# A change to a kernel

A Trainium2 kernel in raw Bass. Each change is traced through the code before it is run; then its result is given, and at the end why.

## The inputs

From the reference program:

~~~python
kernel_name = 'mk_perceiver_d1_seqx_r2_b2b66c'
~~~

The reference program's inputs, by name, type and shape:

~~~text
x: float32 [1, 256, 512]
ctx_1024: float32 [1, 25088, 512]
L0_xattn_Wq: float32 [512, 512]
L0_xattn_Wk: float32 [512, 512]
L0_xattn_Wv: float32 [512, 512]
L0_xattn_Wo: float32 [512, 512]
L0_attn_Wqk: float32 [512, 1024]
L0_attn_bqk: float32 [1024]
L0_attn_Wv: float32 [512, 512]
L0_attn_bv: float32 [512]
L0_attn_Wn: float32 [512, 16]
L0_attn_bn: float32 [16]
L0_attn_Wo: float32 [512, 512]
L0_attn_bo: float32 [512]
L0_ffn_w1_w: float32 [2048, 512]
L0_ffn_w1_s: float32 [2048]
L0_ffn_w2_w: float32 [2048, 512]
L0_ffn_w2_s: float32 [2048]
L0_ffn_h1_w: float32 [2048, 2048]
L0_ffn_h1_s: float32 [2048]
L0_ffn_h2_w: float32 [2048, 2048]
L0_ffn_h2_s: float32 [2048]
L0_ffn_w3_w: float32 [512, 2048]
L0_ffn_w3_s: float32 [512]
~~~

## The kernel

This version passes the check below. Parts that the changes do not touch are left out, as marked.

~~~python
from contextlib import ExitStack
import numpy as np
import concourse.bass as bass
from concourse import mybir
F32 = mybir.dt.float32
F32R = mybir.dt.float32r
I32 = mybir.dt.int32
BF16 = mybir.dt.bfloat16
ALU = mybir.AluOpType
ACT = mybir.ActivationFunctionType
P = 128
L = 256
E = 512
S = 25088
H = 16
D = E // H
HID = 2048
KE = E // P
KH = HID // P
LT = L // P
HG = P // D
G = H // HG
CH = 512
NC = S // CH
TC = CH // P
HE = E // 2
HS = CH // 2
# ... lines 28 to 30 left out
def f32(ap):
    return ap.bitcast(F32)
class Chain:
    def __init__(self, engine, sem):
        self.engine, self.sem, self.n = engine, sem, 0
    def add(self, instruction):
# ... lines 37 to 41 left out
class Layernorm:
# ... lines 43 to 52 left out
    def inverse(self, a):
        self.dve.wait_ge(self.sd_ready, self.done + a + 1)
        self.chain.wait(self.chain.add(self.nc.vector.reciprocal(self.mv[:, a, 3:4], self.mv[:, a, 2:3])))
    def normalised(self, a, at, xn_ready):
        mv = self.mv
        self.nc.vector.tensor_scalar(self.xn[:, a, at], self.x[:, a, at], mv[:, a, 0:1], mv[:, a, 3:4],
                                     ALU.subtract, ALU.mult).then_inc(xn_ready, 1)
# ... lines 60 to 70 left out
def cross_attention(nc, x, ctxT, wqT, wkT, wvT, woT, wqk, wv, bv, wo, w_all, biases, keep):
    ident, x1, qst, next_weights = keep["ident"], keep["x1"], keep["rows"][0], keep["weights"][1]
    with ExitStack() as stack:
        def sb(name, shape, dt=F32):
            return stack.enter_context(nc.sbuf_tensor(name, shape, dt))
        sem, block = keep["sem"], keep["block"]
# ... lines 77 to 81 left out
        xc = sb("x_combos", [P, 7, 2, 2, HS], F32R)
        gap("before_more_weights", 16)
        more_w = sb("more_weights", [P, 7, 2, 2, HE], F32R)
        wk, wv_c = [first_w[:, i] for i in range(7)], [more_w[:, i] for i in range(7)]
        raw, tmp = sb("ctx_raw", [P, KE, CH]), sb("x_sum", [P, 2, HS])
        gap("before_k_stack", 48)
        kst, kst_f32 = keep["two_types"](stack, "k_stack", [P, 2, 2, HG, 2, HS])
        parts_r, parts = keep["two_types"](stack, "parts", [P, 4, 2, HS])
        kc, vt = parts[:, 0:3], parts[:, 3]
        kr_hi, kr_lo = sb("k_rows_hi", [P, 2, 2, HS], F32R), sb("k_rows_lo", [P, 2, 2, HS], F32R)
        v_r, v = keep["two_types"](stack, "v", [P, 2, TC, E])
        probs = sb("probs", [P, RING_U, HG * L])
# ... lines 94 to 100 stand in the diff
        wq_raw = as_rows(probs[:, 6:8, :])
        x_sb = probs[:, 4, :].rearrange("p (a n) -> p a n", a=LT)
        xn = probs[:, 5, :].rearrange("p (a n) -> p a n", a=LT)
        spare = kst_f32[:, 1, :, :, :, :].rearrange("p i j r n -> p (i j r n)")
        wk_sum = spare[:, 0:2048].rearrange("p (i k n) -> p i k n", i=4, k=2)
        xnT = spare[:, 2048:3072].rearrange("p (k l) -> p k l", k=KE)
        wv_sum = probs[:, 4:6, :].rearrange("p a b -> p (a b)").rearrange("p (i k n) -> p i k n", i=4, k=2)
        qr_hi, qr_lo = (parts_r[:, 2 * b:2 * b + 2, :, :].rearrange("p a r n -> p (a r n)") for b in range(2))
        def as_groups(rows):
            return f32(rows).rearrange("p (g l) -> p g l", g=G)
        w21 = v_r[:, 1, :, :].rearrange("p a n -> p (a n)").rearrange("p (w k b n) -> p w k b n", w=2, k=2, b=2)
        sc = [stack.enter_context(nc.psum_tensor(f"sc{i}", [P, HG * L], F32)) for i in range(2)]
        kp = stack.enter_context(nc.psum_tensor("kp", [P, CH], F32))
        vp = stack.enter_context(nc.psum_tensor("vp", [P, E], F32))
        acc = stack.enter_context(nc.psum_tensor("acc", [P, G, L], F32))
        k2, v2 = (p[:].rearrange("p (r n) -> p r n", r=2) for p in (kp, vp))
        k0 = (k2, sc[0][:, 0:CH].rearrange("p (r n) -> p r n", r=2), k2, k2)
        x_loaded, wq_loaded, wo_loaded = sem("x_loaded"), sem("wq_loaded"), sem("wox_loaded")
        wv_loaded, ctx_loaded = [sem(f"wv_loaded{i}") for i in range(2)], sem("ctx_loaded")
        wk_loaded, ctx0_loaded = [sem(f"wk_loaded{i}") for i in range(3)], [sem(f"ctx0_loaded{i}") for i in range(3)]
# ... lines 121 to 124 left out
        xn1_ready, xn1T_made, xn1T_ready = sem("xn1_ready"), sem("xn1T_made"), sem("xn1T_ready")
        bv_loaded, v1_made, v1_ready = sem("bv_loaded"), sem("v1_made"), sem("v1_ready")
# ... lines 127 to 129 left out
        x_step, x_hi, x_ready = sem("x_step"), sem("x_hi"), sem("x_ready")
        k_made, kt_saved, k11_hi, k11_lo = sem("k_made"), sem("kt_saved"), sem("k11_hi"), sem("k11_lo")
# ... lines 132 to 134 left out
        x0_hi, x0_ready = sem("x0_hi"), sem("x0_ready")
        k0_made, v0_made, v0_saved = sem("k0_made"), sem("v0_made"), sem("v0_saved")
        v_made, vt_saved, v11_saved, v_sum = sem("v_made"), sem("vt_saved"), sem("v11_saved"), sem("v_sum")
# ... lines 138 to 147 stand in the diff
            return w[:, 2 * j:2 * j + 2, HE * i:HE * (i + 1)]
        FIRST_W, COMBOS = ((0, 0), (0, 1), (1, 0), (1, 1)), (6, 3, 4, 7)
        def w_part(w, w_of, lower_left, s, n):
# ... lines 151 to 165 left out
        BY_HALF = [(t, g) for half, groups in enumerate(((0, 1, 2, 3), (2, 3, 0, 1))) for pair in (groups[:2], groups[2:])
                   for t in (2 * half, 2 * half + 1) for g in pair]
        GROUPS_DONE = (2, 3, 0, 1)
        N = TC * G
        PLACE = (4, 5, 2, 3, 6, 7, 8, 0, 1)
        def unit_of(par, n):
# ... lines 172 to 177 stand in the diff
            return before + 1 - N * (1 - par)
        SUMS = {3: ("t", 3), 4: ("t", 2), 5: ("t", 1), 6: (2, 2), 7: (3, 3)}
        K_PART = {"t": 0, 1: 0, 2: 2, 3: 1}
        LOOPED = (NC - 5) // 2 * 2
        assert LOOPED == UNITS and UNIT == TC * PIECE
        def chunks(engine, one):
            def flags(c):
                return c == 0, c + 1 < NC, c + 2 < NC, False
# ... lines 186 to 192 left out
        def _(sp):
            for j in range(2):
                sp.dma_start(quarter(wk_raw, 0, j), quarter(wkT, 0, j)).then_inc(wk_loaded[j], 16)
            sp.dma_start(wk_raw[:, :, HE:E], wkT[:, :, HE:E]).then_inc(wk_loaded[2], 16)
            sp.dma_start(wv_raw[:, :, 0:HE], wvT[:, :, 0:HE]).then_inc(wv_loaded[0], 16)
            sp.dma_start(x_sb, x_rows).then_inc(x_loaded, 16)
            sp.dma_start(wv_raw[:, :, HE:E], wvT[:, :, HE:E]).then_inc(wv_loaded[1], 16)
            sp.dma_start(raw[:, :, HS:CH], ctxT[0][:, :, HS:CH]).then_inc(ctx0_loaded[2], 16)
            sp.dma_start(wq_raw, wqT).then_inc(wq_loaded, 16)
            def stack_rows(m, q, free=False):
                i, half = QUADRANT[q]
                to, at = f32(kst[:, half, i, :, :, :]), q % 2
# ... lines 205 to 208 left out
                for j in range(HG):
                    sp.dma_start(to[0:D, j, :, :], f32(kr_hi[D * j:D * (j + 1), at, :, :])).then_inc(hi_moved[q], 16)
# ... lines 211 to 214 left out
                for j in range(HG):
                    sp.dma_start(to[D:2 * D, j, :, :], f32(kr_lo[D * j:D * (j + 1), at, :, :])).then_inc(lo_moved[q], 16)
                if q == 2 and free:
                    sp.wait_ge(scores_ready, m * (TC * G))
                sp.wait_ge(hi_moved[q], m * MOVED + MOVED)
                sp.dma_start(to[2 * D:3 * D], to[0:D]).then_inc(hi_twice[q], 16)
            def stack_queries():
                to = f32(qst[:, :, :, :])
                sp.wait_ge(q_hi, 1)
                for j in range(HG):
                    sp.dma_start(to[0:D, j, :, :], as_groups(qr_hi)[D * j:D * (j + 1)]).then_inc(q_moved, 16)
                sp.wait_ge(q_moved, MOVED)
                sp.dma_start(to[D:2 * D], to[0:D]).then_inc(q_stacked, 16)
# ... lines 228 to 233 left out
            sp.dma_start(x1[:], x_rows).then_inc(x_loaded, 16)
            wn, bqk, bn = biases
            sp.dma_start(keep["wn"][:], wn).then_inc(keep["bias_loaded"], 16)
            sp.dma_start(keep["bqk"][:], bqk).then_inc(keep["bias_loaded"], 16)
# ... lines 238 to 254 stand in the diff
            nc.gpsimd.memset(keep["eps"][:], EPS).then_inc(one_ready, 1)
            nc.gpsimd.memset(keep["one"][:, 0:1], 1.0).then_inc(one_ready, 1)
            nc.gpsimd.memset(zeros[:], 0.0).then_inc(zeros_ready, 1)
# ... lines 258 to 263 left out
        def _(act):
            for k in range(2):
                nc.scalar.dma_start(quarter(raw, 0, k), quarter(ctxT[0], 0, k)).then_inc(ctx0_loaded[k], 16)
            act.wait_ge(one_ready, 2)
            table(nc, keep, ACT.Sqrt)
            def queries_from(a):
                act.wait_ge(xnT_made, a + 1)
                nc.scalar.activation(xnT[:, :, a * P:(a + 1) * P], sc[1][:, a * E:(a + 1) * E].rearrange(
                    "p (k l) -> p k l", k=KE), ACT.Copy).then_inc(xnT_ready, 1)
            def sigmoid(c, par, n, at, first):
                t, g = at
                act.wait_ge(scores_ready, c * (TC * G) + (n + 1))
# ... lines 276 to 281 left out
                nc.scalar.activation(probs[:, place(par, n), :], sc[g % 2][:], ACT.Sigmoid).then_inc(probs_ready, 1)
            def k_part(m):
                act.wait_ge(k_made, (m - 1) * 7 + 1)
                nc.scalar.activation(kc[:, 0, :, :], k2, ACT.Copy).then_inc(kt_saved, 1)
            def v_part(m):
                act.wait_ge(v_made, (m - 1) * 7 + 1)
                nc.scalar.activation(vt[:], v2, ACT.Copy).then_inc(vt_saved, 1)
            def k_first(m, first=False):
                act.wait_ge(k_made, (m - 1) * 7 + 2)
                if not first:
                    act.wait_ge(hi_moved[2], m * MOVED)
                nc.scalar.activation(kr_hi[:, 0, :, :], k2, ACT.Copy).then_inc(k11_hi, 1)
            def v_first(m, par):
                act.wait_ge(v_made, (m - 1) * 7 + 2)
                nc.scalar.activation(v_at(par, 0), v2, ACT.Copy).then_inc(v11_saved, 1)
            def wk_round(n):
# ... lines 298 to 301 left out
                source, to = w_part(wk_raw, wk, 0, wk_sum, n)
                nc.scalar.activation(to[:, :, 0, :], source, ACT.Copy).then_inc(wk_hi, 1)
            def wv_round(n):
# ... lines 305 to 308 left out
                source, to = w_part(wv_raw, wv_c, 1, wv_sum, n)
                nc.scalar.activation(to[:, :, 0, :], source, ACT.Copy).then_inc(wv_hi, 1)
            def x0_round(n):
                act.wait_ge(ctx0_loaded[n - 1 if n <= 2 else 2], 16)
                source, to = x0_part(n)
# ... lines 314 to 343 left out
            nc.scalar.dma_start(raw[:], ctxT[1]).then_inc(ctx_loaded, 16)
# ... lines 345 to 350 left out
            nc.scalar.activation(qr_hi, sc[0][:], ACT.Copy, scale=SCALE).then_inc(q_hi, 1)
            to = f32(qst[:, :, :, :])
            k0_part(2)
            act.wait_ge(q_lo, 1)
            for j in range(HG):
                nc.scalar.dma_start(to[2 * D:3 * D, j, :, :], as_groups(qr_lo)[D * j:D * (j + 1)]).then_inc(q_stacked, 16)
# ... lines 357 to 359 left out
            def one(c, par, first, k_next, split_next, looped):
# ... lines 361 to 365 left out
                keys_ahead = k_next and not split_next
                saved = (0, 3) if par == 0 and not first else (1, 3)
                for n, at in enumerate(BY_HALF):
                    sigmoid(c, par, n, at, first)
                    if k_next and n == saved[0]:
                        k_part(m)
                        if not keys_ahead:
                            v_part(m)
                    elif k_next and n == saved[1]:
                        k_first(m)
                        if keys_ahead:
                            v_part(m)
                        else:
                            v_first(m, 1 - par)
# ... lines 380 to 387 stand in the diff
            chunks(act, one)
            table(nc, keep, ACT.Sqrt)
            for a in range(LT):
                root(nc, act, keep, mv, var_ready, sd_ready, LT, a)
# ... lines 392 to 399 stand in the diff
            norm = Layernorm(nc, dve, x_sb, xn, stats, mv, own, var_ready, sd_ready, 0)
            def x_sums(n, i):
                b11, b12, b21, b22 = (quarter(raw, j, k) for k in range(2) for j in range(2))
                if i == 3:
                    nc.vector.tensor_tensor(b11, b12, b11, ALU.subtract).then_inc(x_step, 1)
                    dve.wait_ge(x_step, n * 4 + 1)
                    nc.vector.tensor_tensor(tmp[:], b22, b11, ALU.subtract).then_inc(x_step, 1)
                    dve.wait_ge(x_step, n * 4 + 2)
                elif i == 4:
                    nc.vector.tensor_tensor(b12, b22, b12, ALU.subtract).then_inc(x_step, 1)
                    dve.wait_ge(x_step, n * 4 + 3)
                elif i == 5:
                    nc.vector.tensor_tensor(tmp[:], b21, tmp[:], ALU.subtract).then_inc(x_step, 1)
                    dve.wait_ge(x_step, n * 4 + 4)
            def x_rest(n, i):
                dve.wait_ge(x_hi, n * 7 + i)
                nc.vector.tensor_tensor(xc[:, i - 1, :, 1, :], x_source(raw, i), f32(xc[:, i - 1, :, 0, :]),
                                        ALU.subtract).then_inc(x_ready, 1)
            def x_combo(m, i, first=False):
# ... lines 419 to 421 left out
                if not first:
                    dve.wait_ge(v_made, (m - 2) * 7 + i)
# ... lines 424 to 427 left out
                nc.vector.tensor_copy(xc[:, i - 1, :, 0, :], x_source(raw, i)).then_inc(x_hi, 1)
                x_rest(m - 1, i)
            def wk_rest(n):
                dve.wait_ge(wk_hi, n)
                source, to = w_part(wk_raw, wk, 0, wk_sum, n)
                nc.vector.tensor_tensor(to[:, :, 1, :], source, f32(to[:, :, 0, :]), ALU.subtract).then_inc(wk_ready, 1)
            def wv_rest(n):
                dve.wait_ge(wv_hi, n)
                source, to = w_part(wv_raw, wv_c, 1, wv_sum, n)
                nc.vector.tensor_tensor(to[:, :, 1, :], source, f32(to[:, :, 0, :]), ALU.subtract).then_inc(wv_ready, 1)
            def w_sum(w, s, n, summed):
                if n == 1:
                    nc.vector.tensor_tensor(s[:, 0], quarter(w, 1, 0), quarter(w, 1, 1), ALU.add).then_inc(summed, 1)
# ... lines 441 to 448 left out
            def x0_rest(n):
                dve.wait_ge(x0_hi, n)
                source, to = x0_part(n)
# ... lines 452 to 466 left out
            def k_summed(m, i, first=False):
                add, q = SUMS[i]
                to = kc[:, K_PART[q], :, :]
                dve.wait_ge(k_made, (m - 1) * 7 + i)
                nc.vector.tensor_tensor(to, kc[:, K_PART[add], :, :], k2, ALU.add).then_inc(k_sum, 1)
                if i >= 5:
                    dve.wait_ge(k_sum, (m - 1) * 5 + (i - 2))
                    at = q % 2
# ... lines 475 to 484 left out
            def k_rest(m, i):
                q = SUMS[i][1]
                to, at = kc[:, K_PART[q], :, :], q % 2
                dve.wait_ge(k_hi, m * 3 + (i - 4))
                nc.vector.tensor_tensor(kr_lo[:, at, :, :], to, f32(kr_hi[:, at, :, :]), ALU.subtract).then_inc(k_lo, 1)
            def v_summed(m, par, i):
                add, q = SUMS[i]
                dve.wait_ge(v_made, (m - 1) * 7 + i)
                nc.vector.tensor_tensor(v_at(par, q), vt[:] if add == "t" else v_at(par, add), v2,
                                        ALU.add).then_inc(v_sum, 1)
# ... lines 495 to 527 left out
            nc.vector.scalar_tensor_tensor(out=qr_lo, in0=sc[0][:], scalar=SCALE, in1=f32(qr_hi),
                                           op0=ALU.mult, op1=ALU.subtract).then_inc(q_lo, 1)
# ... lines 530 to 537 left out
            def one(c, par, first, k_next, split_next, looped):
# ... lines 539 to 550 left out
                for i in range(2, 8):
                    if i > 2:
                        k_summed(m, i)
                        if split_next:
                            v_summed(m, 1 - par, i)
                    if i >= 5:
                        k_rest(m, i)
                    if split_next:
                        for n in combos.get(i, ()):
                            x_combo(c + 2, n)
                    if looped:
# ... lines 562 to 587 stand in the diff
            keep_clock(nc, keep, kp[:], 8)
            for b in range(G * L // 512):
                nc.tensor.matmul(acc[:, 2 * b:2 * b + 2, :], zeros[:, 0:P], zeros[:], start=True, stop=True,
                                 skip_group_check=True)
            def transposed(a):
                pe.wait_ge(xn_ready, a + 1)
                for k in range(KE):
                    last = nc.tensor.transpose(sc[1][:, a * E + k * P:a * E + (k + 1) * P],
                                               xn[:, a, k * P:(k + 1) * P], ident[:])
                last.then_inc(xnT_made, 1)
            TERMS = ((0, 0), (1, 0), (0, 1))
            FRESH = (1, 3, 6)
            def k_product(m, i, first=False, rows=(0, 1)):
# ... lines 601 to 620 left out
                if rows[-1] == 1:
                    last.then_inc(k_made, 1)
# ... lines 623 to 854 left out
            pe.wait_ge(wo_loaded, 16)
            def transpose_norm(a):
                pe.wait_ge(xn1_ready, a + 1)
                for k in range(KE):
# ... lines 859 to 884 stand in the diff
    w_rounded, w_split = keep["w_rounded"], keep["w_split"]
    SW = L + P
    with ExitStack() as stack:
# ... lines 888 to 895 stand in the diff
        v = keep["v"]
        kT = keep["rows"][1][:, 3, :, :]
        xn = kT.rearrange("p g l -> p (g l)").rearrange("p (a n) -> p a n", a=LT)
        n_inv, heads, n_rows = sb("n_inv", [H, L]), sb("heads", [H, G, P]), sb("n_rows", [P, G, L])
# ... lines 900 to 905 stand in the diff
        xT_psum = stack.enter_context(nc.psum_tensor("xT_psum", [P, LT, E], F32))
        cx_p = xT_psum[:, :, :].rearrange("p a n -> p (a n)").rearrange("p (g l) -> p g l", g=G)
        rows_p, n_p = cx_p, st_p[0:H, 0, 0:L]
        def norm_of(a):
            return xT_psum[:, a, :].rearrange("p (k l) -> p k l", k=KE)
        HALVES = (slice(0, HE), slice(HE, E))
        out_p = (qk_p[0][:].rearrange("p b n -> p (b n)"), qk_p[1][:, 0, :], st_p[:, 2, 0:HE])
        xT_p = (norm_of(0), xT_psum[:, 1, 0:2 * P].rearrange("p (k l) -> p k l", k=2),
                st_p[:, 3, 0:2 * P].rearrange("p (k l) -> p k l", k=2))
        def x_part(x, n):
            return x[:, :, 0:P] if n == 0 else x[:, 2 * n - 2:2 * n, P:L]
        bias_loaded, bo_loaded = keep["bias_loaded"], sem("bo_loaded")
        mask_one, heads_one, heads_step, const_ready = (
            sem("mask_one"), sem("heads_one"), sem("heads_step"), sem("const2_ready"))
        chain, var_ready, sd_ready, shift_ready = sem("chain2"), sem("var2"), sem("sd2"), sem("shift2_ready")
        xn_ready = [sem(f"xn2_ready{a}") for a in range(LT)]
        n_made, bn_ready, n_ready, rows_made, rows_ready = (
# ... lines 923 to 928 stand in the diff
        xT_made, x_rounded = sem("xT_made"), sem("x_rounded")
        @block.sync
# ... lines 931 to 942 stand in the diff
            nc.gpsimd.memset(ones[:], 1.0).then_inc(ones_ready, 1)
            nc.gpsimd.memset(heads[:], 1.0).then_inc(heads_one, 1)
            nc.gpsimd.memset(mask[:], 1.0).then_inc(mask_one, 1)
            pool.wait_ge(heads_one, 1)
            nc.gpsimd.affine_select(out=heads[:], in_=heads[:], compare_op=ALU.is_ge, fill=0.0, base=0,
                                    pattern=[[P, G], [1, P]], channel_multiplier=-D).then_inc(heads_step, 1)
            pool.wait_ge(heads_step, 1)
            nc.gpsimd.affine_select(out=heads[:], in_=heads[:], compare_op=ALU.is_ge, fill=0.0, base=D - 1,
                                    pattern=[[-P, G], [-1, P]], channel_multiplier=D).then_inc(const_ready, 1)
# ... lines 952 to 957 left out
        def _(act):
            act.wait_ge(bias_loaded, 16 * 3)
            for g in range(G):
                act.wait_ge(qk_made, g + 1)
                nc.scalar.activation(qT[:, g, :], qk_p[g % 2][:, 0, :], ACT.Identity,
                                     bias=bqk_sb[:, g:g + 1]).then_inc(q_ready, 1)
                if g == 0:
                    act.wait_ge(bn_ready, 1)
# ... lines 966 to 974 stand in the diff
                                 scale=mv[:, 0, 3:4]).then_inc(xn_ready[0], 1)
            root(nc, act, keep, mv, var_ready, sd_ready, 0, 1)
            for n in range(3):
                act.wait_ge(xT_made, n + 1)
                nc.scalar.activation(x_part(x_hi, n), xT_p[n], ACT.Copy).then_inc(x_rounded, 1)
            table(nc, keep, ACT.Silu)
        @block.vector
        def _(dve):
            dve.wait_ge(bias_loaded, 16 * 3)
            nc.vector.tensor_scalar_mul(bn_neg[:], bn_sb[:], -1.0).then_inc(bn_ready, 1)
            def keys(g):
                dve.wait_ge(q_ready, g + 1)
                nc.vector.tensor_scalar_add(kT[:, g, :], qk_p[g % 2][:, 1, :],
                                            bqk_sb[:, KE + g:KE + g + 1]).then_inc(k_ready, 1)
            def masked(g):
                dve.wait_ge(st_made, g + 1)
                nc.vector.tensor_tensor(st[:, g * HG:(g + 1) * HG, :], st_p[:, :, 0:SW],
                                        mask[:].unsqueeze(1).to_broadcast([P, HG, SW]), ALU.mult).then_inc(st_ready, 1)
# ... lines 993 to 998 stand in the diff
                                        ALU.subtract).then_inc(w_split, 1)
            keys(0)
            dve.wait_ge(bo_loaded, 16)
            for a in range(LT):
                nc.vector.tensor_tensor(x1[:, a, :], x1[:, a, :], bo_sb[:], ALU.add).then_inc(x1b_ready, 1)
# ... lines 1004 to 1019 left out
            masked(2)
            dve.wait_ge(cx_made, 2)
# ... lines 1022 to 1030 stand in the diff
            w_rest(1)
            own = Chain(dve, chain)
            norm = Layernorm(nc, dve, x2, xn, stats, mv, own, var_ready, sd_ready, 0)
            def summed(n, a, at):
                dve.wait_ge(out_made, n + 1)
                nc.vector.tensor_tensor(x2[:, a, at], out_p[n], x1[:, a, at], ALU.add).then_inc(x2_ready, 1)
                dve.wait_ge(x2_ready, n + 1)
                norm.sums(a, at, n)
            summed(0, 0, slice(0, E))
            norm.variance(0, 0)
# ... lines 1041 to 1045 left out
            norm.variance(1, slice(1, 3))
            norm.inverse(1)
            for at in HALVES:
                norm.normalised(1, at, xn_ready[1])
            for n in range(3):
                dve.wait_ge(x_rounded, n + 1)
                nc.vector.tensor_tensor(x_part(x_lo, n), xT_p[n], f32(x_part(x_hi, n)),
# ... lines 1053 to 1067 stand in the diff
                pe.wait_ge(k_ready, g + 1)
                if g:
                    pe.wait_ge(st_ready, g)
                else:
                    pe.wait_ge(n_ready, 1)
                    pe.wait_ge(keep["v1_ready"], LT)
                for j in range(HG):
                    rows = slice(D * j, D * (j + 1))
                    nc.tensor.matmul(st_p[:, j, 0:L], kT[rows, g, 0:P], qT[rows, g, :], start=True, stop=True)
                    last = nc.tensor.matmul(st_p[:, j, L:SW], kT[rows, g, P:L], qT[rows, g, P:L],
                                            start=True, stop=True)
                last.then_inc(st_made, 1)
            def weigh(g):
# ... lines 1081 to 1083 left out
                for s in range(LT):
                    for j in range(HG):
                        h = g * HG + j
                        last = nc.tensor.matmul(cx_p[D * j:D * (j + 1), g, s * P:L], v[:, s, h * D:(h + 1) * D],
                                                st[:, h, s * L:s * L + L - s * P], start=s == 0, stop=s == LT - 1)
                last.then_inc(cx_made, 1)
# ... lines 1090 to 1097 stand in the diff
            pe.wait_ge(const_ready, 1)
            for g in range(G):
                last = nc.tensor.matmul(rows_p[:, g, :], heads[:, g, :], n_inv[:], start=True, stop=True)
# ... lines 1101 to 1104 left out
            queries_keys(3)
            scores(2)
            weigh(0)
# ... lines 1108 to 1135 stand in the diff
                if n == 0:
                    pe.wait_ge(xn_ready[0], 1)
                else:
                    pe.wait_ge(xn_ready[1], n)
                for k in slices:
                    last = nc.tensor.transpose(xT_p[n][:, k - slices[0], :], xn[:, a, k * P:(k + 1) * P], ident[:])
                last.then_inc(xT_made, 1)
# ... lines 1143 to 1149 left out
RING = 4
AHEAD = 2
# ... lines 1152 to 1168 left out
def mlp(nc, w_all, out, keep):
    x2, raw, raw_loaded = keep["x2"], keep["raw"], keep["raw_loaded"]
    w_hi, w_lo, w_rounded, w_split = keep["w_hi"], keep["w_lo"], keep["w_rounded"], keep["w_split"]
    with ExitStack() as stack:
        def sb(name, shape, dt=F32):
            return stack.enter_context(nc.sbuf_tensor(name, shape, dt))
        sem, block = keep["sem"], keep["block"]
# ... lines 1176 to 1183 left out
        py = [stack.enter_context(nc.psum_tensor(f"py{i}", [P, E], F32)) for i in range(LT)]
# ... lines 1185 to 1202 left out
        def _(act):
            act.wait_ge(scales_loaded, 16 * 5)
            def w_round(layer, i, q):
                at = (q + AHEAD) % RING
# ... lines 1207 to 1231 left out
        def _(dve):
            dve.wait_ge(scales_loaded, 16 * 5)
            def hidden(exact):
                def w_rest(layer, i, q):
                    at = (q + AHEAD) % RING
# ... lines 1237 to 1275 left out
        def _(pe):
            def multiply(exact):
                def terms(w_hi, w_lo, x_hi, x_lo):
# ... lines 1279 to 1281 left out
                def one(layer, i, q):
                    pe.wait_ge(w_split, i * RING + (FIRST[layer] + q + 1))
                    if layer == 1:
                        hi = w_hi[:, q, :].rearrange("p (w o k n) -> p w o k n", w=2, o=2, k=KE)
                        lo = w_lo[:, q, :].rearrange("p (w o k n) -> p w o k n", w=2, o=2, k=KE)
# ... lines 1287 to 1298 left out
                    elif layer < 4:
                        hi = w_hi[:, q, :].rearrange("p (k n) -> p k n", k=KH)
                        lo = w_lo[:, q, :].rearrange("p (k n) -> p k n", k=KH)
# ... lines 1302 to 1312 left out
                    else:
                        hi = w_hi[:, q, :].rearrange("p (k n) -> p k n", k=4)
                        lo = w_lo[:, q, :].rearrange("p (k n) -> p k n", k=4)
                        pe.wait_ge(h_ready, 2 * KH + 4 * q + 4)
                        for a in range(LT):
                            rows = slice(a * P, (a + 1) * P)
# ... lines 1319 to 1334 left out
def build(nc, x, ctxT, wqT, wkT, wvT, woT, wqk, bqk, wv, bv, wn, bn, wo, bo,
          w_all, s1, s2, sh1, sh2, s3, out):
    with ExitStack() as stack:
        def sb(name, shape, dt=F32):
            return stack.enter_context(nc.sbuf_tensor(name, shape, dt))
        def sem(name):
            return stack.enter_context(nc.semaphore(name))
        def two_types(stack, name, shape):
            with nc.sbuf_tensor(f"{name}_r", shape, F32R) as as_f32r:
                pass
            as_f32 = stack.enter_context(nc.sbuf_tensor(name, shape, F32))
            return as_f32r, as_f32
# ... lines 1347 to 1357 stand in the diff
        cross_attention(nc, x, ctxT, wqT, wkT, wvT, woT, wqk, wv, bv, wo, w_all, (wn, bqk, bn), keep)
        keep |= {"any_inexact": sb("any_inexact", [1, 1], mybir.dt.int32), "inexact_ready": sem("any_inexact_ready"),
                 "x2": sb("x2", [P, LT, E]), "raw": sb("w_raw", [P, RING, UNIT]),
                 "before_w_hi": sb("before_w_hi", [P, 120]), "w_hi": sb("w_hi", [P, RING, UNIT], F32R), "w_lo": sb("w_lo", [P, RING, UNIT], F32R),
                 "scales": sb("scales", [P, 4, KH]), "s3": sb("s3_sb", [P, E]), "scales_loaded": sem("scales_ld"),
                 "x_hi": keep["rows"][0][:, 0, :, :], "x_lo": keep["rows"][0][:, 1, :, :], "x_split": sem("x_split"),
                 "raw_loaded": [sem(f"raw_loaded{q}") for q in range(RING)],
                 "w_rounded": sem("w_rounded"), "w_split": sem("w_split")}
        self_attention(nc, (s1, s2, sh1, sh2), s3, bo, w_all, keep)
        mlp(nc, w_all, out, keep)
# ... lines 1368 to 1405 left out
~~~

## The check

Each version is built for the chip and then run in the instruction-level simulator with its race detector on. The run must end, and the outputs must be finite and agree with the reference within bounds. A version can fail by a data race, a semaphore race, a deadlock, NaN or inf, wrong values, a read of memory that it has not written, or a refusal by the build. The simulator fills memory that was never written with NaN and refuses most reads of bytes that still belong to an earlier tile. The race detector takes semaphore waits and drains, with what follows from them, as order. Queue order serves between TensorE's matmuls and transposes, except in the row-tile case below; on another engine it does not order a compute instruction's write after an earlier compute instruction's read, whatever the distance. It also counts as data races, when nothing orders them, two engines on one PSUM bank and 32-partition quadrant, reads included; two matmuls from different row tiles of one tiling mode into one bank and quadrant; and two Pool instructions in which different Q7 cores both read or both write the same 16 partitions, the cores being counted from each operand's start partition. A wait on an engine's compute instruction covers its earlier compute instructions. Most reads of SBUF or PSUM bytes last written under another tensor's name are refused, padding included.

## Change 1, to the kernel above

~~~diff
--- before.py
+++ after.py
@@ -94,7 +94,19 @@
         stats, mv = sb("ln_stats", [P, LT, 6]), sb("ln_mv", [P, LT, 4])
         zeros = keep["zeros"]
         piece, bias, bits = next_weights[:, 3, 2:4, :].bitcast(I32), tmp[:].rearrange("p k n -> p (k n)"), keep["bits"]
-        oT, wo_sb = v[:, 0, 0:2, :].rearrange("p a n -> p (a n)").rearrange("p (g l) -> p g l", g=G), raw
+        def as_slices(ap):
+            return ap.rearrange("p a b c n -> p (a b c n)").rearrange("p (k n) -> p k n", k=KE)
+        oT = [v_r[:, 1, 2 * b:2 * b + 2, :].rearrange("p a n -> p (a n)").rearrange("p (g l) -> p g l", g=G)
+              for b in range(2)]
+        later = keep["weights"][0]
+        wo_x = as_slices(xc[:, 0:2]), as_slices(more_w[:, 0:2])
+        keep["wv"] = as_slices(xc[:, 2:4]), later[:, 0]
+        keep["wq"] = as_slices(xc[:, 4:6]), later[:, 1]
+        keep["wk"] = as_slices(more_w[:, 4:6]), later[:, 2]
+        keep["wo"] = (kst[:, 1, 1, :, :, :].rearrange("p j r n -> p (j r n)").rearrange("p (k n) -> p k n", k=KE),
+                      later[:, 3])
+        keep["wn_parts"] = [more_w[:, 6, 0, 0, 64 * b:64 * b + 64].rearrange("p (k h) -> p k h", k=KE) for b in range(2)]
+        keep["xnT"] = keep["rows"][0][:, 1, :, :], xc[:, 6].rearrange("p a b n -> p (a b) n")
         def as_rows(ap):
             return ap.rearrange("p a b -> p (a b)").rearrange("p (k n) -> p k n", k=KE)
         wk_raw, wv_raw = as_rows(probs[:, 0:2, :]), as_rows(probs[:, 2:4, :])
@@ -138,10 +150,14 @@
         scores_ready, probs_ready, probs_used = sem("scores_ready"), sem("probs_ready"), sem("probs_used")
         piece_loaded = [sem(f"piece_loaded{i}") for i in range(2)]
         piece_used = sem("piece_used")
-        o_saved, o_projected, x1_ready = sem("o_saved"), sem("o_projected"), sem("x1_ready")
+        o_hi, o_saved, o_projected, x1_ready = sem("o_hi"), sem("o_saved"), sem("o_projected"), sem("x1_ready")
+        later_hi, wo_split, wv_split = sem("later_hi"), sem("wo_split"), sem("wv_split")
+        wq_split, wk_split, wn_split = sem("wq_split"), sem("wk_split"), sem("wn_split")
+        wo_hi, xn1T_hi = sem("wo_hi"), sem("xn1T_hi")
         x_rows = x[0].rearrange("(a p) n -> p a n", p=P)
         SCALE = float(D) ** -0.5
         MOVED = HG * 16
+        keep |= {"wq_split": wq_split, "wk_split": wk_split, "wn_split": wn_split, "wo_hi": wo_hi, "v1_made": v1_made}
         keep |= {"v_made": v_made, "v_sum": v_sum, "o_projected": o_projected, "v1_ready": v1_ready,
                  "xn1T_ready": xn1T_ready}
         def quarter(w, i, j):
@@ -172,6 +188,8 @@
             return n + N * (1 - par)
         def place(par, n):
             return PLACE[unit_of(par, n) % RING_U]
+        def transposed_norm(a):
+            return sc[0][:, a * E:(a + 1) * E].rearrange("p (k l) -> p k l", k=KE)
         def weighed_of(par, n):
             u = unit_of(par, n)
             before = u - RING_U if u >= RING_U else max(w for w in range(2 * N) if w % RING_U == u) - 2 * N
@@ -238,17 +256,13 @@
             sp.dma_start(keep["bn"][:], bn).then_inc(keep["bias_loaded"], 16)
             def one(c, par, first, k_next, split_next, looped):
                 m = c + 1
+                if k_next and not split_next:
+                    sp.wait_ge(x_ready, 7 * (NC - 1))
+                    sp.dma_start(raw[:], woT).then_inc(wo_loaded, 16)
                 if k_next:
                     for q in range(4):
                         stack_rows(m, q, True)
             chunks(sp, one)
-            sp.wait_ge(x_ready, 7 * (NC - 1))
-            sp.dma_start(wo_sb[:], woT).then_inc(wo_loaded, 16)
-            sp.wait_ge(k_made, (NC - 1) * 7)
-            sp.dma_start(next_weights[:, 0, :, :], wv).then_inc(keep["wv_loaded"], 16)
-            sp.dma_start(next_weights[:, 1, :, :], wqk[:, :, 0:E]).then_inc(keep["wqk_loaded"], 16)
-            sp.dma_start(next_weights[:, 2, :, :], wqk[:, :, E:2 * E]).then_inc(keep["wqk_loaded"], 16)
-            sp.dma_start(next_weights[:, 3, :, :], wo).then_inc(keep["wo_loaded"], 16)
             sp.dma_start(bias, bv.partition_broadcast(P)).then_inc(bv_loaded, 16)
         @block.gpsimd
         def _(pool):
@@ -380,8 +394,14 @@
                         if split_next:
                             act.wait_ge(x_ready, c * 7 + 7)
                             nc.scalar.dma_start(raw[:], ctxT[c + 2]).then_inc(ctx_loaded, 16)
+                    if keys_ahead and n == 13:
+                        v_first(m, 1 - par)
                     if keys_ahead and n == 15:
-                        v_first(m, 1 - par)
+                        act.wait_ge(k_made, (NC - 1) * 7)
+                        nc.scalar.dma_start(next_weights[:, 0], wv).then_inc(keep["wv_loaded"], 16)
+                        nc.scalar.dma_start(next_weights[:, 1], wqk[:, :, 0:E]).then_inc(keep["wq_loaded"], 16)
+                        nc.scalar.dma_start(next_weights[:, 2], wqk[:, :, E:2 * E]).then_inc(keep["wk_loaded"], 16)
+                        nc.scalar.dma_start(next_weights[:, 3], wo).then_inc(keep["wo_loaded"], 16)
                     if looped and n in ((10, 15) if par == 1 else (6, 12)):
                         for t in (0, 1) if n in (10, 6) else (2, 3):
                             scan_piece(t)
@@ -392,8 +412,10 @@
                 if a == LT - 1:
                     table(nc, keep, ACT.Exp)
                 act.wait_ge(xn1T_made, a + 1)
-                nc.scalar.activation(keep["xnT"][:, :, a * P:(a + 1) * P], sc[0][:, a * E:(a + 1) * E].rearrange(
-                    "p (k l) -> p k l", k=KE), ACT.Copy).then_inc(xn1T_ready, 1)
+                nc.scalar.activation(keep["xnT"][0][:, :, a * P:(a + 1) * P], transposed_norm(a),
+                                     ACT.Copy).then_inc(xn1T_hi, 1)
+            act.wait_ge(keep["wo_loaded"], 16)
+            nc.scalar.activation(keep["wo"][0], next_weights[:, 3], ACT.Copy).then_inc(wo_hi, 1)
         @block.vector
         def _(dve):
             own = Chain(dve, chain)
@@ -562,26 +584,71 @@
                         for piece_of, t in pieces.get(i, ()):
                             scanned(piece_of, t)
                 if not split_next:
-                    for i in range(3, 8):
-                        v_summed(m, 1 - par, i)
+                    dve.wait_ge(wo_loaded, 16)
+                    dve.wait_ge(v_made, (m - 1) * 7 + 2)
+                    later_round(wo_x[0], raw[:], 1)
+                    later_rest(wo_x, raw, slice(0, KE), wo_split)
+                    v_summed(m, 1 - par, 3)
+                    v_summed(m, 1 - par, 4)
+                    dve.wait_ge(keep["wv_loaded"], 16)
+                    later_round(keep["wv"][0], next_weights[:, 0], 2)
+                    v_summed(m, 1 - par, 5)
+                    later_rest(keep["wv"], next_weights[:, 0], slice(0, 2), wv_split)
+                    v_summed(m, 1 - par, 6)
+                    later_rest(keep["wv"], next_weights[:, 0], slice(2, KE), wv_split)
+                    v_summed(m, 1 - par, 7)
+            def later_round(to, source, n):
+                nc.vector.tensor_copy(to, source).then_inc(later_hi, 1)
+                dve.wait_ge(later_hi, n)
+            def later_rest(parts_of, source, at, ready):
+                hi, lo = parts_of
+                nc.vector.tensor_tensor(lo[:, at], source[:, at], f32(hi[:, at]), ALU.subtract).then_inc(ready, 1)
             chunks(dve, one)
+            dve.wait_ge(keep["wq_loaded"], 16)
+            dve.wait_ge(v_made, (NC - 1) * 7 - 1)
+            later_round(keep["wq"][0], next_weights[:, 1], 3)
+            later_rest(keep["wq"], next_weights[:, 1], slice(0, KE), wq_split)
+            dve.wait_ge(keep["wk_loaded"], 16)
+            later_round(keep["wk"][0], next_weights[:, 2], 4)
+            later_rest(keep["wk"], next_weights[:, 2], slice(0, KE), wk_split)
+            dve.wait_ge(v_made, (NC - 1) * 7)
+            dve.wait_ge(keep["bias_loaded"], 16 * 3)
+            later_round(keep["wn_parts"][0], keep["wn"][:], 5)
+            later_rest(keep["wn_parts"], keep["wn"], slice(0, KE), wn_split)
             dve.wait_ge(piece_used, UNITS * TC + 1)
-            for g in GROUPS_DONE:
+            for n, g in enumerate(GROUPS_DONE):
                 dve.wait_ge(probs_used, NC * N - (0 if g < 2 else TC))
-                nc.vector.tensor_copy(oT[:, g, :], acc[:, g, :]).then_inc(o_saved, 1)
+                nc.vector.tensor_copy(oT[0][:, g, :], acc[:, g, :]).then_inc(o_hi, 1)
+                dve.wait_ge(o_hi, n + 1)
+                nc.vector.tensor_tensor(oT[1][:, g, :], acc[:, g, :], f32(oT[0][:, g, :]),
+                                        ALU.subtract).then_inc(o_saved, 1)
             dve.wait_ge(x_loaded, 32)
             norm = Layernorm(nc, dve, x1, keep["xn"], stats, mv, own, var_ready, sd_ready, LT)
-            for a, projected in enumerate((kp, vp)):
+            def projected(a, made):
                 dve.wait_ge(o_projected, a + 1)
-                nc.vector.tensor_tensor(x1[:, a, :], x1[:, a, :], projected[:], ALU.add).then_inc(x1_ready, 1)
+                nc.vector.tensor_tensor(x1[:, a, :], x1[:, a, :], made[:], ALU.add).then_inc(x1_ready, 1)
                 dve.wait_ge(x1_ready, a + 1)
                 norm.moments(a)
-                norm.inverse(a)
-                norm.normalised(a, slice(0, E), xn1_ready)
+            def xnT_rest(a):
+                dve.wait_ge(xn1T_hi, a + 1)
+                at = slice(a * P, (a + 1) * P)
+                nc.vector.tensor_tensor(keep["xnT"][1][:, :, at], transposed_norm(a), f32(keep["xnT"][0][:, :, at]),
+                                        ALU.subtract).then_inc(xn1T_ready, 1)
+            projected(0, kp)
+            norm.inverse(0)
+            norm.normalised(0, slice(0, E), xn1_ready)
+            projected(1, vp)
+            xnT_rest(0)
+            norm.inverse(1)
+            norm.normalised(1, slice(0, E), xn1_ready)
+            xnT_rest(1)
             dve.wait_ge(bv_loaded, 16)
             for a, made in enumerate((kp, vp)):
                 dve.wait_ge(v1_made, a + 1)
                 nc.vector.tensor_tensor(keep["v"][:, a, :], made[:], bias, ALU.add).then_inc(v1_ready, 1)
+                if a == 0:
+                    dve.wait_ge(wo_hi, 1)
+                    later_rest(keep["wo"], next_weights[:, 3], slice(0, KE), keep["wo_split"])
         @block.tensor
         def _(pe):
             pe.wait_ge(zeros_ready, 1)
@@ -859,26 +926,33 @@
                     last = nc.tensor.transpose(sc[0][:, a * E + k * P:a * E + (k + 1) * P],
                                                keep["xn"][:, a, k * P:(k + 1) * P], ident[:])
                 last.then_inc(xn1T_made, 1)
-            def v_self(a, to):
-                pe.wait_ge(x1_ready, a + 1)
-                pe.wait_ge(xn1T_ready, a + 1)
-                for k in range(KE):
-                    if a == 0 and k == KE - 1:
-                        transpose_norm(1)
-                    last = nc.tensor.matmul(to[:], keep["xnT"][:, k, a * P:(a + 1) * P], next_weights[:, 0, k, :],
-                                            start=k == 0, stop=k == KE - 1)
-                last.then_inc(v1_made, 1)
+            def v_self(a, to, terms):
+                for w, b in terms:
+                    if b:
+                        pe.wait_ge(xn1T_ready, a + 1)
+                    for k in range(KE):
+                        last = nc.tensor.matmul(to[:], keep["xnT"][b][:, k, a * P:(a + 1) * P], keep["wv"][w][:, k, :],
+                                                start=k + w + b == 0, stop=b == 1 and k == KE - 1)
+                if b:
+                    last.then_inc(v1_made, 1)
+            pe.wait_ge(wo_split, 1)
             for a, to in enumerate((kp, vp)):
                 for n, g in enumerate(GROUPS_DONE):
-                    if a == 1 and n == G - 1:
-                        transpose_norm(0)
                     pe.wait_ge(o_saved, n + 1)
-                    last = nc.tensor.matmul(to[:], oT[:, g, a * P:(a + 1) * P], wo_sb[:, g, :],
-                                            start=n == 0, stop=n == G - 1)
+                    for w, b in TERMS:
+                        last = nc.tensor.matmul(to[:], oT[b][:, g, a * P:(a + 1) * P], wo_x[w][:, g, :],
+                                                start=n + w + b == 0, stop=n == G - 1 and b == 1)
                 last.then_inc(o_projected, 1)
-            pe.wait_ge(keep["wv_loaded"], 16)
-            v_self(0, kp)
-            v_self(1, vp)
+            transpose_norm(0)
+            pe.wait_ge(wv_split, 2)
+            pe.wait_ge(x1_ready, 1)
+            pe.wait_ge(xn1T_hi, 1)
+            v_self(0, kp, TERMS[:2])
+            transpose_norm(1)
+            v_self(0, kp, TERMS[2:])
+            pe.wait_ge(x1_ready, 2)
+            pe.wait_ge(xn1T_hi, 2)
+            v_self(1, vp, TERMS)
 def self_attention(nc, scales, s3, bo, w_all, keep):
     ident, x1, x2, x_hi, x_lo = keep["ident"], keep["x1"], keep["x2"], keep["x_hi"], keep["x_lo"]
     raw, raw_loaded, w_hi, w_lo = keep["raw"], keep["raw_loaded"], keep["w_hi"], keep["w_lo"]
@@ -888,8 +962,8 @@
         def sb(name, shape, dt=F32):
             return stack.enter_context(nc.sbuf_tensor(name, shape, dt))
         sem, block = keep["sem"], keep["block"]
-        wq_sb, wk_sb, wo_sb = (keep["weights"][1][:, i, :, :] for i in range(1, 4))
-        wn_sb, bqk_sb, bn_sb, bo_sb = keep["wn"], keep["bqk"], keep["bn"], sb("bo_sb", [P, E])
+        TERMS = ((0, 0), (1, 0), (0, 1))
+        wn_parts, bqk_sb, bn_sb, bo_sb = keep["wn_parts"], keep["bqk"], keep["bn"], sb("bo_sb", [P, E])
         bn_neg = sb("bn_neg", [H, 1])
         xnT = keep["xnT"]
         qT = sb("qT", [P, G, L])
@@ -900,6 +974,7 @@
         ones, inexact, differs = sb("ones", [P, 1]), sb("inexact", [P, 1]), sb("differs", [P, PIECE])
         low_bits = sb("low_bits", [P, PIECE], I32)
         mask, st, cT = sb("mask", [P, SW]), sb("st", [P, H, SW]), sb("cT", [P, G, L])
+        cT_parts = [sb(f"cT_part{b}", [P, G, L], F32R) for b in range(2)]
         stats, mv = sb("ln2_stats", [P, LT + 1, 6]), sb("ln2_mv", [P, LT, 5])
         qk_p = [stack.enter_context(nc.psum_tensor(f"qk_p{i}", [P, 2, L], F32)) for i in range(2)]
         st_p = stack.enter_context(nc.psum_tensor("st_p", [P, HG, 512], F32))
@@ -923,6 +998,7 @@
             sem("n_made"), sem("bn_ready"), sem("n_ready"), sem("rows_made"), sem("rows_ready"))
         qk_made, q_ready, k_ready = sem("qk_made"), sem("qs_ready"), sem("ks_ready")
         st_made, st_ready, cx_made, cx_ready = sem("st_made"), sem("st_ready"), sem("cx_made"), sem("cx_ready")
+        cx_hi, cx_split = sem("cx_hi"), sem("cx_split")
         low_bits_ready, differs_ready, inexact_ready = sem("low_bits_ready"), sem("differs_ready"), sem("inexact_ready")
         ones_ready, inexact_made = sem("ones_ready"), sem("inexact_made")
         x1b_ready, out_made, x2_ready = sem("x1b_ready"), sem("out_made"), sem("x2_ready")
@@ -931,12 +1007,14 @@
         def _(sp):
             sp.wait_ge(keep["v_sum"], (NC - 1) * 5)
             sp.dma_start(bo_sb[:], bo.partition_broadcast(P)).then_inc(bo_loaded, 16)
-            sp.wait_ge(keep["v_made"], (NC - 1) * 7)
-            for q in range(RING):
-                sp.dma_start(raw[:, q, :], w_all[q]).then_inc(raw_loaded[q], 16)
             for i, s in enumerate(scales):
                 sp.dma_start(keep["scales"][:, i, :], s).then_inc(keep["scales_loaded"], 16)
             sp.dma_start(keep["s3"][:], s3.partition_broadcast(P)).then_inc(keep["scales_loaded"], 16)
+            sp.wait_ge(keep["v1_made"], LT)
+            sp.dma_start(raw[:, 0, :], w_all[0]).then_inc(raw_loaded[0], 16)
+            sp.wait_ge(qk_made, G)
+            for q in range(1, RING):
+                sp.dma_start(raw[:, q, :], w_all[q]).then_inc(raw_loaded[q], 16)
         @block.gpsimd
         def _(pool):
             pool.wait_ge(keep["o_projected"], LT)
@@ -966,9 +1044,18 @@
                     act.wait_ge(n_made, 1)
                     nc.scalar.activation(n_inv[:], n_p, ACT.Exp, bias=bn_neg[:], scale=-1.0).then_inc(n_ready, 1)
                     table(nc, keep, ACT.Sqrt)
-                if 1 <= g <= AHEAD:
-                    act.wait_ge(raw_loaded[g - 1], 16)
-                    nc.scalar.activation(w_hi[:, g - 1, :], raw[:, g - 1, :], ACT.Copy).then_inc(w_rounded, 1)
+                if g == 1:
+                    act.wait_ge(raw_loaded[0], 16)
+                    nc.scalar.activation(w_hi[:, 0, :], raw[:, 0, :], ACT.Copy).then_inc(w_rounded, 1)
+            def context_round(g):
+                act.wait_ge(cx_ready, g + 1)
+                nc.scalar.activation(cT_parts[0][:, g, :], cT[:, g, :], ACT.Copy).then_inc(cx_hi, 1)
+            for g in range(2):
+                context_round(g)
+            act.wait_ge(raw_loaded[1], 16)
+            nc.scalar.activation(w_hi[:, 1, :], raw[:, 1, :], ACT.Copy).then_inc(w_rounded, 1)
+            for g in range(2, G):
+                context_round(g)
             root(nc, act, keep, mv, var_ready, sd_ready, 0, 0)
             act.wait_ge(shift_ready, 1)
             nc.scalar.activation(xn[:, 0, :], x2[:, 0, :], ACT.Identity, bias=mv[:, 0, 4:5],
@@ -993,6 +1080,10 @@
             def weighed(g):
                 dve.wait_ge(cx_made, g + 1)
                 nc.vector.tensor_tensor(cT[:, g, :], cx_p[:, g, :], n_rows[:, g, :], ALU.mult).then_inc(cx_ready, 1)
+            def context_rest(g):
+                dve.wait_ge(cx_hi, g + 1)
+                nc.vector.tensor_tensor(cT_parts[1][:, g, :], cT[:, g, :], f32(cT_parts[0][:, g, :]),
+                                        ALU.subtract).then_inc(cx_split, 1)
             def w_rest(q):
                 dve.wait_ge(w_rounded, q + 1)
                 nc.vector.tensor_tensor(w_lo[:, q, :], raw[:, q, :], f32(w_hi[:, q, :]),
@@ -1022,9 +1113,12 @@
             weighed(0)
             weighed(1)
             masked(3)
-            dve.wait_ge(cx_made, G)
+            context_rest(0)
+            context_rest(1)
             weighed(2)
             weighed(3)
+            context_rest(2)
+            context_rest(3)
             dve.wait_ge(inexact_made, 1)
             nc.vector.tensor_copy(keep["any_inexact"][:], st_p[0:1, 0, 0:1]).then_inc(keep["inexact_ready"], 1)
             dve.wait_ge(x1b_ready, LT)
@@ -1053,15 +1147,17 @@
                                         ALU.subtract).then_inc(keep["x_split"], 1)
         @block.tensor
         def _(pe):
-            pe.wait_ge(keep["wqk_loaded"], 32)
+            pe.wait_ge(keep["wq_split"], 1)
+            pe.wait_ge(keep["wk_split"], 1)
             def queries_keys(g):
                 if g > 1:
                     pe.wait_ge(q_ready, g - 1)
                     pe.wait_ge(k_ready, g - 1)
-                for b in range(2):
-                    for k in range(KE):
-                        last = nc.tensor.matmul(qk_p[g % 2][:, b, :], (wq_sb, wk_sb)[b][:, k, g * P:(g + 1) * P],
-                                                xnT[:, k, :], start=k == 0, stop=k == KE - 1)
+                for b, parts_of in enumerate((keep["wq"], keep["wk"])):
+                    for w, x in TERMS:
+                        for k in range(KE):
+                            last = nc.tensor.matmul(qk_p[g % 2][:, b, :], parts_of[w][:, k, g * P:(g + 1) * P],
+                                                    xnT[x][:, k, :], start=k + w + x == 0, stop=x == 1 and k == KE - 1)
                 last.then_inc(qk_made, 1)
             def scores(g):
                 pe.wait_ge(q_ready, g + 1)
@@ -1090,8 +1186,11 @@
             pe.wait_ge(keep["xn1T_ready"], LT)
             queries_keys(0)
             pe.wait_ge(bias_loaded, 16 * 3)
-            for k in range(KE):
-                last = nc.tensor.matmul(n_p, wn_sb[:, k, :], xnT[:, k, :], start=k == 0, stop=k == KE - 1)
+            pe.wait_ge(keep["wn_split"], 1)
+            for w, x in TERMS:
+                for k in range(KE):
+                    last = nc.tensor.matmul(n_p, wn_parts[w][:, k, :], xnT[x][:, k, :],
+                                            start=k + w + x == 0, stop=x == 1 and k == KE - 1)
             last.then_inc(n_made, 1)
             queries_keys(1)
             pe.wait_ge(n_ready, 1)
@@ -1108,28 +1207,29 @@
             weigh(1)
             scores(3)
             weigh(2)
-            pe.wait_ge(keep["wo_loaded"], 16)
+            pe.wait_ge(keep["wo_split"], 1)
             pe.wait_ge(q_ready, G)
             pe.wait_ge(k_ready, G)
             def project(n, groups):
                 a, at = (0, slice(0, E)) if n == 0 else (1, HALVES[n - 1])
                 for g in groups:
-                    pe.wait_ge(cx_ready, g + 1)
-                    last = nc.tensor.matmul(out_p[n], cT[:, g, a * P:(a + 1) * P], wo_sb[:, g, at],
-                                            start=g == 0, stop=g == G - 1)
+                    pe.wait_ge(cx_split, g + 1)
+                    for w, x in TERMS:
+                        last = nc.tensor.matmul(out_p[n], cT_parts[x][:, g, a * P:(a + 1) * P],
+                                                keep["wo"][w][:, g, at], start=g + w + x == 0, stop=g == G - 1 and x == 1)
                 if g == G - 1:
                     last.then_inc(out_made, 1)
             project(0, (0, 1))
             weigh(3)
-            project(1, (0,))
+            project(1, (0, 1))
             pe.wait_ge(st_ready, G)
-            project(2, (0,))
+            project(2, (0, 1))
             pe.wait_ge(ones_ready, 1)
             pe.wait_ge(inexact_ready, 1)
             nc.tensor.matmul(st_p[0:1, 0, 0:1], inexact[:], ones[:], start=True, stop=True).then_inc(inexact_made, 1)
             project(0, (2, 3))
-            project(1, (1, 2, 3))
-            project(2, (1, 2, 3))
+            project(1, (2, 3))
+            project(2, (2, 3))
             keep_clock(nc, keep, st_p[:, 1, :], 4)
             def transpose_norm(n):
                 a, slices = (0, range(KE)) if n == 0 else (1, range(2 * n - 2, 2 * n))
@@ -1347,11 +1447,10 @@
         keep = {"ident": sb("ident", [P, P]), "x1": sb("x1", [P, LT, E]), "bits": sb("bits", [P, PIECE], I32),
                 "zeros": sb("zeros", [P, 512], BF16), "one": sb("one", [P, 8]), "tables": 0, "eps": sb("eps", [P, 1]),
                 "weights": two_types(stack, "weights", [P, 4, KE, E]), "rows": two_types(stack, "rows", [P, HG, G, L]), "two_types": two_types,
-                "wv_loaded": sem("wvs_ld"), "wqk_loaded": sem("wqks_ld"), "wo_loaded": sem("wos_ld"),
+                "wv_loaded": sem("wvs_ld"), "wq_loaded": sem("wqs_ld"), "wk_loaded": sem("wks_ld"), "wo_split": sem("wos_split"), "wo_loaded": sem("wos_ld"),
                 "sem": sem, "block": stack.enter_context(nc.Block())}
         rows = keep["rows"][1]
         keep["xn"] = rows[:, 0, :, :].rearrange("p g l -> p (g l)").rearrange("p (a n) -> p a n", a=LT)
-        keep["xnT"] = rows[:, 1, :, :]
         keep["v"] = rows[:, 2, :, :].rearrange("p g l -> p (g l)").rearrange("p (a n) -> p a n", a=LT)
         keep |= {"wn": sb("wn_sb", [P, KE, H]), "bqk": sb("bqk_sb", [P, 2 * KE]),
                  "bn": sb("bn_sb", [H, 1]), "bias_loaded": sem("bias_ld")}
~~~

### Trace

1. Hunks in order.
   - Allocation: `oT` becomes two F32R halves of `v_r[:, 1]`. `wo_x`, `keep["wv"]`, `keep["wq"]`, `keep["wk"]`, `keep["wo"]`, `wn_parts` and `xnT` become hi/lo views of `xc`, `more_w`, `kst`, `weights` and `rows`.
   - Semaphores for the splits; `transposed_norm` views `sc[0]`.
   - SP: woT moves into the chunk where `k_next and not split_next`; the later weight loads leave SP.
   - ACT: `v_first` moves to n == 13, weight DMAs go at n == 15, then `xn1T_hi` and `wo_hi`.
   - DVE: later splits, `oT` split, `xnT_rest`.
   - PE: three-term `v_self` and output projection.
   - Self attention: raw loads moved, `cT_parts`, `context_round`, `context_rest`, DVE order around `weighed(2)`, three-term products, `project` regrouped.
   - `build`: semaphore names.

2. Chunk numbers. NC = 25088/512 = 49. `split_next` is false and `k_next` true only at c = 47, so m = 48. SP waits `x_ready` 7*48 = 336, all raised in DVE's c ≤ 47 work, before loading woT into `raw`. DVE raises `x_ready` after it has waited `x_hi`, so DVE's reads of `raw` are covered. Closed.

3. `wo_x` lies in `xc[:, 0:2]` and `more_w[:, 0:2]`, 2*2*2*256 = 2048 columns each, equal to KE*E. Are products 1 and 2 still reading them? `dve.wait_ge(v_made, (m - 1) * 7 + 2)` gives 331, and k products ended at the `k_summed(m, 7)` wait of 336. `keep["wv"][0]` in `xc[:, 2:4]` follows `v_summed(m, 1 - par, 4)`, whose wait is 333. `wq` and `wk` follow 335 (six products), `wn_parts` 336. `later_hi` runs 1 to 5 in program order. All closed.

4. The lo parts in `later` share bytes with `next_weights`. Each `later_rest` reads a slice under the DMA's name and writes the same slice under the F32R name; wv slices 0:2 and 2:4 are disjoint, so no read meets the other name. PE waits `wv_split` 2, `wq_split`, `wk_split`, `wo_split`. Closed.

5. Deadlock at c = 47? DVE waits `wv_loaded` before `v_summed(…, 5)`, and ACT issues that load after sigmoid n = 15. A cycle would need PE to place v product 6 before scores 15. The PE chunk body is left out, so this stays undecided.

6. `oT` is written after `probs_used` 784 − 4 = 780 for groups 2 and 3. The last four weighings read slices t = 2, 3 of one v slot; `oT[1]` covers slot 1, slices 2 and 3. Chunk 48 has chunk 0's parity, and `w21` occupies slot 1 at the start, which suggests slot 0 for both. `v_at` is left out, so this cannot be settled.

7. `transposed_norm(a)` is one bank of `sc[0]` per a. ACT writes hi from bank a, DVE waits `xn1T_hi` a + 1, and PE's `transpose_norm(1)` goes to the other bank. PE's self-attention writes begin after `xn1T_ready` 2. `v_self(0)` writes `kp` after `x1_ready` 1, when the DVE add has read it. Closed.

8. `raw[:, 0]` loads after `v1_made` 2, so wv and `wo_x` are done; rows 1 to 3 after `qk_made` 4, so wq hi and `xnT` lo are done. `w_hi[:, 0]` is written by ACT at g == 1, before `queries_keys(3)` has read `more_w[:, 4:6]`. By printed sizes, after `any_inexact` (32 bytes if padded), x2, w_raw and 480 bytes, `w_hi[0]` ends near 45568, while `more_w[4]` starts at 45056 plus the gap. Whether they touch depends on `gap` and on allocations at lines 77 to 81, left out. Noted as a risk only.

9. Self attention, DVE around `weighed`. Printed before: `masked(3)`, `dve.wait_ge(cx_made, G)`, `weighed(2)`, `weighed(3)`. After: `masked(3)`, `context_rest(0)`, `context_rest(1)`, `weighed(2)`, `weighed(3)`. The removed wait took G = 4; `weighed(2)` itself waits only `cx_made` 3.

10. Which bank? `cx_p` is `xT_psum` [P, 2, 512] fp32 seen as [P, 4, 256]: groups 0 and 1 fill one 2 KiB bank, groups 2 and 3 the next. `weigh(3)` writes `cx_p[D * j:D * (j + 1), 3, ...]` for j = 0 to 3, all four quadrants of the bank that `weighed(2)` reads. The Trainium skill's PSUM page says engines on one bank and quadrant collide even at different columns, and that hardware does not arbitrate.

11. Does anything still order them? PE runs `weigh(2)` (`cx_made` 3), waits `wo_split`, `q_ready` and `k_ready`, then `project(0, (0, 1))` waiting `cx_split` 2, then `weigh(3)`. `cx_split` 2 comes from `context_rest(1)`, which precedes `weighed(2)` on DVE. So after it DVE may start `weighed(2)` while PE finishes twelve projection matmuls and goes on to `weigh(3)`. `st_ready` 4 comes from `masked(3)`, earlier still.

12. Could lines 1081 to 1083, left out in `weigh`, hold a wait for `cx_ready` 3? In the passing version DVE waited `cx_made` 4 before `weighed(2)`, so such a wait before `weigh(3)` would have deadlocked. The diff does not alter those lines. Hence none exists. The sibling pair keeps its guard: `dve.wait_ge(cx_made, 2)` stands before `weighed(0)`. The other direction is open too: nothing makes `weighed(2)` wait for `weigh(3)`.

13. Remaining places. ACT: `context_round(2)` waits `cx_ready` 3, and w_hi 1 waits `raw_loaded[1]`, which depends on `qk_made` 4 only; no cycle appears. `project` waits `cx_split` 3 and 4 after `weigh(3)`; satisfiable. Growth is 8 KiB of `cT_parts`, in a phase whose printed sizes stay below cross attention's.

14. Weighing. Undecided items in steps 5, 6 and 8 rest on unseen lines. The finding of steps 9 to 12 rests on printed ones: a DVE read and PE writes in one PSUM bank and the same quadrants, without order on any schedule. The forecast is that the race detector reports it.

Verdict before the run: it fails with a data race (chance of passing: 6 in 100).

### Result

The version failed with a data race.

~~~text
PsumBankConflict: PSUM bank conflict (core 0): PE WRITE(xT_psum) and the earlier DVE READ(xT_psum) both use PSUM bank 7, partitions 0-31, and nothing orders them: the earlier instruction is DVE instruction #1952 and engine PE is only synchronized with DVE instructions through #1951.
Prior Instruction I-4907 : DVE TensorTensor wait:S[cx_made]>=3 out=[dt.float32@cT_set+512:[[1024, 128], [1, 256]]] in=[dt.float32@xT_psum_set+512:[[1024, 128], [1, 256]], dt.float32@n_rows_set+512:[[1024, 128], [1, 256]]] op=AluOpType.mult  update:S[cx_ready]++1
Current Instruction I-5161 :  PE Matmult wait:S[st_ready]>=4 out=[dt.float32@xT_psum_set+768:[[1024, 32], [1, 256]]] in=[dt.float32@st_set+4608:[[6144, 128], [1, 256]], dt.float32@rows_set+2432:[[4096, 128], [1, 32]]] start_tensor_calc=True stop_tensor_calc=False tile_size=(128, 32) tile_position=(0, 0) 
~~~

## Trying a fix

Steps 9 to 12 found this: DVE #1952 is `weighed(2)`, waiting `cx_made` 3 and reading `xT_psum` from column 512; the PE write at 768 is `weigh(3)`, same bank 7. The repair must supply `cx_made` 4 before `weighed(2)`, after the `context_rest` calls that feed `cx_split` 2 to PE.

~~~diff
--- before.py
+++ after.py
@@ -1116,4 +1116,5 @@
             context_rest(0)
             context_rest(1)
+            dve.wait_ge(cx_made, G)
             weighed(2)
             weighed(3)
~~~

With the wait, `weighed(2)` and `weighed(3)`, DVE reads of bank 7, both follow `weigh(3)`. No cycle arises: PE needs `cx_split` 2 and `st_ready` 4 first, and both precede the wait on DVE; later `cx_split` counts are needed only after `weigh(3)`. No space is added. The remaining risk is a fault in the transposes, the closing sums or the MLP that this stop hid, such as an overlap resting on left-out allocations. Chance of passing: 86 in 100.

The patched version passed the check.

The run confirms the cause and the forecast; the patched version was not run on a chip. The patch cures the fault: `weighed(2)` can no longer read the bank before the last matmul of `weigh(3)` has completed. It gives up the overlap of these two and takes back one deleted line, leaving the rest of the change in place. The "must" in the text before this run is too strong: a wait by PE for `cx_ready` 3 before `weigh(3)` would order the same pair the other way round. That alternative was not run.

## Why change 1 failed

The deciding rule is on the Trainium skill's PSUM page, and the run bears it out: a TensorE write and a VectorE read in one bank and quadrant collide even at disjoint columns. Before the change the deleted wait protected these lines, its last count being raised by the final matmul of `weigh(3)`. The page records error 1004 and wrong data for overlapping accesses, so a chip run whose timing overlaps them is harmed.

The trace in hindsight. The forecast before the first run was right, and steps 9 to 12 decided it. One count in step 11 is false: `project(0, (0, 1))` issues six matmuls, three terms for each of two groups, not twelve, and only the three of group 1 follow the `cx_split` 2 wait. The conclusion does not rest on that count.

Step 12 inferred from the passing order that the left-out lines of `weigh` hold no wait for `cx_ready` 3. The passing run of the patched version agrees: with such a wait, `weigh(3)` and `weighed(2)` would have waited for each other.

Steps 5, 6 and 8 rested on left-out lines. The patched version passed the same check with those parts unchanged, which settles the doubts about a deadlock, `oT` and `w_hi` for the simulator.

To carry over. When a change removes or reorders a wait before an access to PSUM, check which bank and quadrant it shares with the accesses of the other engines, reads included: a wait that covers the data itself need not cover a neighbouring group in the same bank and quadrant.
